# A change to a kernel

A Trainium2 kernel in raw Bass. Each change is traced through the code before it is run; then its result is given, and at the end why.

## The inputs

From the reference program:

~~~python
kernel_name = 'mk_decoder_preln_d2_seqx_r8_105e98'
~~~

The reference program's inputs, by name, type and shape:

~~~text
x: float32 [16, 128, 256]
ctx_1024: float32 [16, 128, 128]
mask_BxS2_bf1: bool [16, 128]
L0_attn_Wqkv: float32 [768, 256]
L0_attn_Wout: float32 [256, 256]
L0_xattn_Wq: float32 [256, 2048]
L0_xattn_Wk: float32 [128, 2048]
L0_xattn_Wv: float32 [128, 2048]
L0_xattn_Wo: float32 [2048, 256]
L0_xattn_gq: float32 [128]
L0_xattn_gk: float32 [128]
L0_ffn_router_weight: float32 [8, 256]
L0_ffn_sh_gate: float32 [1024, 256]
L0_ffn_sh_up: float32 [1024, 256]
L0_ffn_sh_down: float32 [256, 1024]
L0_ffn_r_gate: float32 [128, 256]
L0_ffn_r_up: float32 [128, 256]
L0_ffn_r_down: float32 [256, 128]
L1_attn_Wq: float32 [256, 256]
L1_attn_bq: float32 [256]
L1_attn_Wk: float32 [256, 64]
L1_attn_bk: float32 [64]
L1_attn_Wv: float32 [256, 64]
L1_attn_bv: float32 [64]
L1_attn_Wo: float32 [256, 256]
L1_attn_bo: float32 [256]
L1_xattn_Wq: float32 [256, 2048]
L1_xattn_Wk: float32 [128, 1024]
L1_xattn_Wv: float32 [128, 1024]
L1_xattn_Wo: float32 [2048, 256]
L1_ffn_gate_w: float32 [1024, 256]
L1_ffn_up_w: float32 [1024, 256]
L1_ffn_down_w: float32 [256, 1024]
~~~

## The kernel

This version passes the check below. Parts that the changes do not touch are left out, as marked.

~~~python
import numpy as np
import concourse.bass as bass
from concourse import mybir
from contextlib import ExitStack
F32 = mybir.dt.float32
BF16 = mybir.dt.bfloat16
F32R = mybir.dt.float32r
I32 = mybir.dt.int32
HIGH_BITS = -(1 << 12)
ALU = mybir.AluOpType
ACT = mybir.ActivationFunctionType
AX = mybir.AxisListType
P = 128
BATCHES = 16
PARTS = ((0, 0), (0, 1), (1, 0))
EMBED = 256
# ... lines 17 to 19 left out
def nonneg(count):
    return max(count, 0) if isinstance(count, int) else count
class Chain:
    def __init__(self, engine, sem, per):
        self.engine, self.sem, self.per = engine, sem, per
# ... lines 25 to 42 left out
class Core:
    def __init__(self, nc, ctx):
        self.nc, self.ctx = nc, ctx
        self.x = ctx.enter_context(nc.sbuf_tensor("x", [P, BATCHES * EMBED], F32))
        self.mean = ctx.enter_context(nc.sbuf_tensor("mean", [P, BATCHES], F32))
        self.variance = ctx.enter_context(nc.sbuf_tensor("variance", [P, BATCHES], F32))
        self.rstd = ctx.enter_context(nc.sbuf_tensor("rstd", [P, BATCHES], F32))
        self.minus_half = ctx.enter_context(nc.sbuf_tensor("minus_half", [P, BATCHES], F32))
        self.ident = ctx.enter_context(nc.sbuf_tensor("ident", [P, P], F32))
        self.ident_bf = ctx.enter_context(nc.sbuf_tensor("ident_bf", [P, P], BF16))
        self.minus_ident_bf = ctx.enter_context(nc.sbuf_tensor("minus_ident_bf", [P, P], BF16))
        self.ones_bf = ctx.enter_context(nc.sbuf_tensor("ones_bf", [P, P], BF16))
        self.ones = ctx.enter_context(nc.sbuf_tensor("ones", [P, P], F32))
        self.gains = ctx.enter_context(nc.sbuf_tensor("gains", [P, 2], F32))
        self.least_scale = ctx.enter_context(nc.sbuf_tensor("least_scale", [P, 1], F32))
        self.grouped_columns = ctx.enter_context(nc.sbuf_tensor("grouped_columns", [P, 3 * EC + 8], F32))
        self.grouped_row = ctx.enter_context(nc.sbuf_tensor("grouped_row", [1, EMBED], F32))
        self.mask = ctx.enter_context(nc.sbuf_tensor("mask", [P, BATCHES], mybir.dt.uint8))
        self.constants_loaded = ctx.enter_context(nc.semaphore("constants_loaded"))
        self.region = [ctx.enter_context(nc.sbuf_tensor("weights_even", [P, 10240], F32)), None]
        self.banks = [ctx.enter_context(nc.psum_tensor(f"bank{n}", [P, 512], F32)) for n in range(8)]
        self.semaphores = [[ctx.enter_context(nc.semaphore(f"layer_{parity}_{k}")) for k in range(SEMAPHORES)]
                           for parity in ("even", "odd")]
        self.x_loaded = [ctx.enter_context(nc.semaphore(f"x_loaded_{c}")) for c in range(4)]
        self.weights_loaded = [ctx.enter_context(nc.semaphore(f"weights_loaded_{n}")) for n in range(6)]
# ... lines 68 to 71 left out
class Layer:
    def __init__(self, core, n, name, ctx):
        self.parity, self.used = n % 2, 0
        self.core, self.nc, self.name, self.ctx = core, core.nc, name, ctx
        self.h = self.sbuf("h", [P, EMBED], F32)
        self.hT = self.sbuf("hT", [P, EC, P], F32)
        self.stats = self.sbuf("stats", [P, 6], F32)
        self.passed = self.sbuf("passed", [P, 1], F32)
        self.mean_var = self.sbuf("mean_var", [P, 2], F32)
        self.h_ready = self.sem("h_ready")
        self.hT_filled = self.sem("hT_filled")
        self.hT_ready = self.sem("hT_ready")
        self.y_filled = self.sem("y_filled")
        self.x_updated = self.sem("x_updated")
        self.tail_chain = self.sem("tail_chain")
    def sbuf(self, name, shape, dtype=F32):
        return self.ctx.enter_context(self.nc.sbuf_tensor(f"{self.name}_{name}", shape, dtype))
    def sem(self, name):
        self.used += 1
        return self.core.semaphores[self.parity][self.used - 1]
    def clear_last_layers_semaphores(self, sp):
        last = [s.num for s in self.core.semaphores[1 - self.parity]]
# ... lines 94 to 127 left out
class Statistics:
    def __init__(self, layer, name, batches):
        self.core, self.batches = layer.core, batches
        self.stats = layer.sbuf(f"{name}_stats", [P, batches, 6])
        self.mean_var = layer.sbuf(f"{name}_mean_var", [P, batches, 2])
        self.stats_ready, self.mean_var_ready = layer.sem(f"{name}_stats_ready"), layer.sem(f"{name}_mean_var_ready")
        self.variance_ready, self.rstd_ready = layer.sem(f"{name}_variance_ready"), layer.sem(f"{name}_rstd_ready")
    def dve(self, dve, first, k=1):
        core, columns = self.core, slice(first, first + self.batches)
# ... lines 137 to 147 left out
    def pool_rstd(self, pool, first, k=1):
        core, columns = self.core, slice(first, first + self.batches)
# ... lines 150 to 154 left out
def setup(nc, core, x_dram, ident_dram, weights, dram):
    with ExitStack() as ctx:
        layer = Layer(core, 1, "setup", ctx)
# ... lines 158 to 162 left out
        def _(sp):
# ... lines 164 to 175 left out
        def _(pool):
# ... lines 177 to 183 left out
        def _(act):
# ... lines 185 to 188 left out
        def _(dve):
            dve.wait_ge(core.x_loaded[0], 16)
            stats.dve(dve, 0)
def load_weights(sp, core, n, dram, places=None, parts=2):
    columns = dram.shape[1]
# ... lines 194 to 203 left out
def batch_there(b):
    return not isinstance(b, int) or 0 <= b < BATCHES
def causal_attention(nc, core, dram, weights, next_weights, high_weights, low_weights):
# ... lines 207 to 209 left out
    SCALE = float(D) ** -0.5
# ... lines 211 to 214 left out
    with ExitStack() as ctx:
        layer = Layer(core, n, "causal", ctx)
        sem, sbuf = layer.sem, layer.sbuf
        region = core.region[n]
        at = 0
        def place(columns, pattern=None, **sizes):
# ... lines 221 to 246 left out
        SLICE = SPLIT_COLUMNS // BATCHES
# ... lines 248 to 280 left out
        def _(sp):
# ... lines 282 to 285 left out
        def _(pool):
# ... lines 287 to 305 left out
            def split_weights(b, s):
# ... lines 307 to 311 left out
                pool.tensor_tensor(slice_of(high_weights, b), part, slice_of(low_weights, b).bitcast(F32),
                                   ALU.subtract).then_inc(weights_split, 1)
# ... lines 314 to 326 left out
        def _(act):
# ... lines 328 to 332 left out
            def copy_headsT(b):
                act.wait_ge(headsT_filled, b + 1)
                act.wait_ge(layer.y_filled, nonneg(b))
# ... lines 336 to 365 left out
            def copy_values(b, s):
                act.wait_ge(constants_ready, 2)
                act.wait_ge(v_filled, b + 1)
                act.wait_ge(layer.y_filled, nonneg(b - 2))
# ... lines 370 to 403 left out
        def _(dve):
# ... lines 405 to 440 left out
            def update_x(b):
                dve.wait_ge(layer.y_filled, b + 1)
# ... lines 443 to 483 left out
        def _(pe):
# ... lines 485 to 549 left out
            def project_heads(b):
# ... lines 551 to 554 left out
                last.then_inc(layer.y_filled, 1)
# ... lines 556 to 602 left out
                    scores(t + 1, 1 - s, 1)
                    scores_transposed(t + 1, 1 - s, 0)
            batches(pe, step)
BLOCK = 32
FP8_MAX, LEAST_SCALE = 448.0, 1e-30
LEAST_NORMAL = 2.0 ** -6
# ... lines 609 to 619 stand in the diff
                                    core.least_scale[:, 0:1].to_broadcast([P, scratch.blocks]), ALU.mult, ALU.max)
def dve_scale(dve, core, source, scratch, step, done):
    step(dve.tensor_reduce(scratch.largest[:, :], source.rearrange("p (b k) -> p b k", k=BLOCK), AX.X,
                           ALU.max, apply_absolute_value=True))
    step(dve_block_scale(dve, core, scratch))
    step(dve.reciprocal(scratch.inverse[:, :], scratch.scale[:, :]))
    step(dve.tensor_tensor(scratch.scaled[:, :].rearrange("p (b k) -> p b k", k=BLOCK),
                           source.rearrange("p (b k) -> p b k", k=BLOCK),
                           scratch.inverse[:, :].unsqueeze(2).to_broadcast([P, scratch.blocks, BLOCK]), ALU.mult))
    step(dve.tensor_scalar(scratch.rounder[:, :].bitcast(I32), scratch.scaled[:, :].bitcast(I32), EXPONENT_BITS, None,
                           ALU.bitwise_and))
    dve.tensor_scalar(scratch.rounder[:, :], scratch.rounder[:, :], LEAST_NORMAL, ROUNDER, ALU.max, ALU.mult)\
       .then_inc(done, 1)
def pool_round(pool, scratch, out, step, done):
# ... lines 634 to 657 left out
def normed_cross_attention(nc, core, dram, next_weights, high_weights, low_weights):
# ... lines 659 to 663 left out
    with ExitStack() as ctx:
        layer = Layer(core, n, "cross1", ctx)
        sem, sbuf = layer.sem, layer.sbuf
# ... lines 667 to 678 left out
        high = [sbuf(f"high{s}", [P, EC + 1, P], F32R) for s in range(2)]
        low = [sbuf(f"low{s}", [P, EC + 1, P], F32R) for s in range(2)]
# ... lines 681 to 688 left out
        bank_q, bank_k, bank_qT, bank_kT, bank_scores, bank_probsT, bank_out, bank_y = core.banks
# ... lines 690 to 714 left out
        def _(sp):
# ... lines 716 to 728 left out
        def _(pool):
# ... lines 730 to 752 left out
            def low_context(b, s):
                pool.wait_ge(context_high, b + 1)
                pool.tensor_tensor(context_halves[s][1][:, :], context[s][:, :],
                                   context_halves[s][0][:, :].bitcast(F32), ALU.subtract).then_inc(context_low, 1)
# ... lines 757 to 773 left out
        def _(act):
# ... lines 775 to 791 left out
            def exponentials(i, x):
# ... lines 793 to 795 left out
                for j in range(PER):
                    last = act.activation(probs[x][:, j, :], bank_scores[:, j * P:(j + 1) * P], ACT.Exp,
                                          scale=q_rms[x][:, j:j + 1], bias=shift[x][:, j:j + 1],
# ... lines 799 to 804 left out
            def square_k(i):
                act.wait_ge(k_filled, i + 1)
                act.wait_ge(k_summed, nonneg(i))
                act.activation(k_squares, four(bank_k), ACT.Square, scale=float(D) ** -0.5).then_inc(k_squared, 1)
# ... lines 809 to 812 left out
            def copy_kT(i, x):
                act.wait_ge(kT_filled, i + 1)
                act.wait_ge(scores_filled, nonneg(i - 1))
                act.activation(kT[x], four(bank_kT), ACT.Copy, scale=gain[:, 0:1]).then_inc(kT_ready, 1)
# ... lines 817 to 847 left out
        def _(dve):
            def fused_lows(k):
                dve.wait_ge(fused_high, k + 1)
                dve.tensor_tensor(fused_weights(k, 1), fused_banks[k][:, :], fused_weights(k, 0).bitcast(F32),
                                  ALU.subtract).then_inc(fused_low, 1)
# ... lines 853 to 874 left out
            def make_low_heads(i, x):
                dve.wait_ge(heads_high, i + 1)
                dve.tensor_tensor(heads[x][1][:, :, :], four(bank_out), heads[x][0][:, :, :].bitcast(F32),
                                  ALU.subtract).then_inc(heads_low, 1)
# ... lines 879 to 890 left out
            def make_low(b, s):
                dve.wait_ge(high_ready, b + 1)
                dve.tensor_tensor(low[s][:, :, :], bank_kT[:, 0:EMBED + P].rearrange("p (c t) -> p c t", t=P),
                                  high[s][:, :, :].bitcast(F32), ALU.subtract).then_inc(halves_ready, 1)
# ... lines 895 to 940 left out
        def _(pe):
# ... lines 942 to 961 left out
            def add_halves(out, s, chunks, first_column, g):
                jobs = [(c, a, b) for c in chunks for a, b in PARTS]
                for k, (c, a, b) in enumerate(jobs):
                    at = first_column + c % EC * HEADS * D + g * PER * D
                    half = (high, low)[a][s]
# ... lines 967 to 1017 left out
            def add_output(i, x, b, s, g):
# ... lines 1019 to 1021 left out
                jobs = [(g * PER + j, j, a, c) for j in range(PER) for a, c in PARTS]
# ... lines 1023 to 1059 left out
INTER = 1024
GATE_UP_JOBS, TURNED_EARLY = 2 * EC * INTER // 512, 4
def gate_up_job(k):
    return k % (2 * EC) // EC, k % EC, k // (2 * EC)
def job_source(weights, k, i):
    w, c, half = gate_up_job(k)
    at = w * EC * INTER + (4 * half + i) * EMBED + c * P
    return weights[:, at:at + P]
def job_target(split, k):
    w, c, half = gate_up_job(k)
    at = w * EC * INTER + c * INTER + half * 512
    return split[:, at:at + 512]
def masked_cross_attention(nc, core, dram, next_weights, quantised_h, split):
# ... lines 1073 to 1075 left out
    BOTH = 2
# ... lines 1077 to 1079 left out
    SCALE = float(D) ** -0.5
# ... lines 1081 to 1083 left out
    with ExitStack() as ctx:
        layer = Layer(core, n, "cross4", ctx)
        sem, sbuf = layer.sem, layer.sbuf
# ... lines 1087 to 1117 left out
        SLICE = 3 * EC * 1024 // BATCHES
        scratch = [Scratch(layer, f"weights{k}", SLICE) for k in range(2)]
# ... lines 1120 to 1123 left out
        scratch_h = Scratch(layer, "h", BOTH * EMBED, (h_scaled_at, h_rounder_at))
# ... lines 1125 to 1132 left out
        bank_probsT, bank_out, bank_y = core.banks[4], core.banks[5], core.banks[6:8]
# ... lines 1134 to 1167 left out
        def _(sp):
# ... lines 1169 to 1186 left out
        def _(pool):
# ... lines 1188 to 1197 left out
            def round_h(q, part):
# ... lines 1199 to 1207 left out
                else:
                    pool.wait_ge(h_round_chain, base + 2)
                    pool.tensor_tensor(quantised_h[:, bass.ds(q * BOTH * EMBED, BOTH * EMBED)]
# ... lines 1211 to 1213 left out
                                       .to_broadcast([P, scratch_h.blocks, BLOCK]), ALU.mult).then_inc(h_rounded, 1)
            def low_context(p, s):
                pool.wait_ge(context_high, p + 1)
                pool.tensor_tensor(context_split[s][1][:, :, :], context[s][:, :, :],
                                   context_split[s][0][:, :, :].bitcast(F32), ALU.subtract).then_inc(context_low, 1)
# ... lines 1219 to 1240 left out
        def _(act):
            def normalise_h(b):
                act.wait_ge(h_shift_ready, 2 if b >= LEFT_BY_ONE else 1)
                act.wait_ge(layer.hT_filled, nonneg(b))
                act.activation(layer.h[:, :], core.batch_x(b), ACT.Identity, bias=core.column(h_shift, b),
                               scale=core.column(core.rstd, b)).then_inc(layer.h_ready, 1)
# ... lines 1247 to 1254 left out
            for k in range(FUSED):
                act.wait_ge(fused_filled, k + 1)
                act.activation(fused_weights(k, 0), core.banks[FUSED_BANKS[k]][:, :], ACT.Copy).then_inc(fused_high, 1)
# ... lines 1258 to 1266 left out
            def exponentials(i, x):
# ... lines 1268 to 1270 left out
                for j in range(JOBS):
                    last = act.activation(probs[x][:, j, :], bank_scores[x][:, j * P:(j + 1) * P], ACT.Exp,
                                          scale=SCALE, bias=shift[x][:, j:j + 1], accum_out=sums[x][:, j:j + 1])
# ... lines 1274 to 1295 left out
            def normalise(q):
                act.wait_ge(normed_shift_ready, q + 1)
                act.wait_ge(h_scaled, nonneg(q))
                for k in range(BOTH):
                    last = act.activation(normed[:, k * EMBED:(k + 1) * EMBED], core.batch_x(BOTH * q + k),
                                          ACT.Identity, bias=normed_shift[:, k:k + 1],
                                          scale=core.column(core.rstd, BOTH * q + k))
                last.then_inc(normed_ready, 1)
            def copy_late_weights(jobs):
                act.wait_ge(q_filled, GROUPS * PAIRS)
                for k in jobs:
                    act.wait_ge(turned_filled, k + 1)
                    act.activation(job_target(split[0], k), core.banks[k][:, :], ACT.Copy).then_inc(turned_high, 1)
# ... lines 1309 to 1336 left out
        def _(dve):
# ... lines 1338 to 1363 left out
            def inverse_h(q):
                dve.wait_ge(h_scale_chain, H_STEPS * q + 1)
                dve_block_scale(dve, core, scratch_h).then_inc(h_scale_chain, 1)
                dve.wait_ge(h_scale_chain, H_STEPS * q + 2)
                dve.reciprocal(scratch_h.inverse[:, :], scratch_h.scale[:, :]).then_inc(h_scale_chain, 1)
# ... lines 1369 to 1382 left out
            def make_low_hT(b, s, k):
                dve.wait_ge(high_ready, b + 1)
                dve.tensor_tensor(hT[s][1][:, :, k, :], bank_h[:, 0:EMBED].rearrange("p (c t) -> p c t", c=EC),
                                  hT[s][0][:, :, k, :].bitcast(F32), ALU.subtract).then_inc(low_ready, 1)
            for k in range(FUSED):
                dve.wait_ge(fused_high, k + 1)
                dve.tensor_tensor(fused_weights(k, 1), core.banks[FUSED_BANKS[k]][:, :],
                                  fused_weights(k, 0).bitcast(F32), ALU.subtract).then_inc(fused_low, 1)
                if k in TURNED_AFTER:
                    make_low_hT(TURNED_AFTER.index(k), 0, TURNED_AFTER.index(k))
            def make_low_heads(i, x):
                dve.wait_ge(heads_high, i + 1)
                dve.tensor_tensor(heads[x][1][:, :, :], four(bank_out), heads[x][0][:, :, :].bitcast(F32),
                                  ALU.subtract).then_inc(heads_low, 1)
# ... lines 1397 to 1476 left out
        def _(pe):
# ... lines 1478 to 1508 left out
            def project_q(i, p, s, g):
# ... lines 1510 to 1514 left out
                jobs = [(c, a, b) for c in range(EC) for a, b in PARTS]
# ... lines 1516 to 1543 left out
            def weigh_context(i, p, s, g):
# ... lines 1545 to 1548 left out
                jobs = [(k, a, b) for a, b in ((0, 0), (1, 0), (0, 1)) for k in range(BOTH)]
# ... lines 1550 to 1556 left out
            def add_output(i, x, p, s, g):
# ... lines 1558 to 1560 left out
                jobs = [(k, j, a, b) for k in range(BOTH) for j in range(PER) for a, b in PARTS]
# ... lines 1562 to 1566 left out
            def turn_late_weights(jobs):
                pe.wait_ge(slice_rounded, -(-2 * EC * INTER // SLICE))
# ... lines 1569 to 1599 left out
def gated_mlp(nc, core, dram, next_weights):
    n = 2
    INTER, EXPERTS = 1024, 8
    TILES = INTER // P + 1
    QUAD = 4
# ... lines 1605 to 1610 left out
    with ExitStack() as ctx:
        layer = Layer(core, n, "mlp", ctx)
        sem, sbuf = layer.sem, layer.sbuf
# ... lines 1614 to 1622 left out
        inner = [sbuf(f"inner{s}", [P, QUAD * P]) for s in range(2)]
# ... lines 1624 to 1627 left out
        gap, ratio, both, share, weight_half = (sbuf(f"router{k}", [P, QUAD]) for k in range(5))
        bank_h, bank_y = core.banks[0:2], core.banks[6:8]
        bank_gate, bank_up = [core.banks[2], core.banks[4]], [core.banks[3], core.banks[5]]
# ... lines 1631 to 1653 left out
        def _(sp):
# ... lines 1655 to 1657 left out
        def _(pool):
            def low_inner(i):
                pool.wait_ge(inner_high, i + 1)
                pool.wait_ge(tile_down, downs(i - 2))
                pool.tensor_tensor(halves[i % 2][1][:, :], inner[i % 2][:, :],
                                   halves[i % 2][0][:, :].bitcast(F32), ALU.subtract).then_inc(inner_low, 1)
# ... lines 1664 to 1677 left out
        def _(act):
# ... lines 1679 to 1684 left out
            def high_h(q):
                for c in range(EC):
                    act.wait_ge(layer.hT_filled, EC * q + c + 1)
                    act.wait_ge(tile_filled, TILES * q)
                    act.activation(hT[0][:, c, :], bank_h[c][:, :], ACT.Copy).then_inc(high_ready, 1)
            def tanh_of_gate(i):
                act.wait_ge(tile_filled, i + 1)
                act.wait_ge(gated_ready, nonneg(i - 1))
                act.activation(tanh[i % 2][:, :], bank_gate[i % 2][:, :], ACT.Tanh, scale=0.5).then_inc(tanh_ready, 1)
            def high_inner(i):
# ... lines 1695 to 1697 left out
                act.activation(halves[i % 2][0][:, :], inner[i % 2][:, :], ACT.Copy).then_inc(inner_high, 1)
# ... lines 1699 to 1723 left out
        def _(dve):
            share_step = Chain(dve, share_chain, 3)
            tail_step = Chain(dve, layer.tail_chain, STATISTICS_STEPS)
            def low_weights(k):
                dve.wait_ge(weights_high, k + 1)
                dve.tensor_tensor(of_tile(split_weights[1], k), of_tile(region, k),
                                  of_tile(split_weights[0], k).bitcast(F32), ALU.subtract).then_inc(weights_low, 1)
            def normalise(q, j):
# ... lines 1732 to 1735 left out
                dve.tensor_scalar(h[:, j, :], core.batch_x(b), core.column(core.mean, b), core.column(core.rstd, b),
                                  ALU.subtract, ALU.mult).then_inc(layer.h_ready, 1)
# ... lines 1738 to 1770 left out
            def add_routed(q):
                dve.wait_ge(tile_down, downs(TILES * q))
# ... lines 1773 to 1830 left out
        def _(pe):
# ... lines 1832 to 1839 left out
            def route_strips(q):
# ... lines 1841 to 1844 left out
                jobs = [(half, c) for half in range(2) for c in range(EC)]
# ... lines 1846 to 1857 left out
            def gate_and_up(i, k):
# ... lines 1859 to 1861 left out
                jobs = [(c, a, b) for c in range(EC) for a, b in PARTS]
# ... lines 1863 to 1903 left out
def grouped_attention(nc, core, dram, next_weights):
# ... lines 1905 to 1910 left out
    SCALE = float(D) ** -0.5
    VW = 2 * D
    TILE = 2 * VW
    with ExitStack() as ctx:
        layer = Layer(core, n, "grouped", ctx)
        sem, sbuf = layer.sem, layer.sbuf
# ... lines 1917 to 1920 left out
        columns = core.grouped_columns
# ... lines 1922 to 1957 left out
        def values_of(s, first, width):
            tiles = values[s].rearrange("p (i x) -> p i x", i=EC)[:, :, 0:P]
# ... lines 1960 to 1969 left out
        def _(sp):
# ... lines 1971 to 1973 left out
        def _(pool):
# ... lines 1975 to 2014 left out
        def _(act):
# ... lines 2016 to 2035 left out
            def copy_values(b, s):
                act.wait_ge(constants_ready, 2)
                act.wait_ge(v_filled, b + 1)
                act.wait_ge(layer.y_filled, nonneg(b - 2))
# ... lines 2040 to 2062 left out
            def copy_headsT(b):
                act.wait_ge(headsT_filled, b + 1)
                act.wait_ge(layer.y_filled, nonneg(b))
                act.activation(headsT[:, :, :], bank_misc[:, EMBED:2 * EMBED].rearrange("p (c t) -> p c t", c=EC),
                               ACT.Copy).then_inc(headsT_ready, 1)
            def normalise(b):
                act.wait_ge(layer.hT_filled, nonneg(b))
                act.activation(layer.h[:, :], core.batch_x(b), ACT.Identity, bias=core.column(h_shift, b),
                               scale=core.column(core.rstd, b)).then_inc(layer.h_ready, 1)
# ... lines 2072 to 2117 left out
        def _(dve):
# ... lines 2119 to 2148 left out
            def update_x(b):
                dve.wait_ge(layer.y_filled, b + 1)
# ... lines 2151 to 2185 left out
        def _(pe):
# ... lines 2187 to 2275 left out
            def project_heads(b):
# ... lines 2277 to 2280 left out
                last.then_inc(layer.y_filled, 1)
# ... lines 2282 to 2323 left out
def mx_mlp(nc, core, dram, out, quantised_h, split):
    n = 5
    TILES = INTER // P
    HALVES = INTER // 512
    WEIGHT_JOBS = 3 * EC * INTER // 512
    SCALE_STEPS = 5
    VERY_LAST, PIECES = BATCHES - 1, 2
    PIECE = INTER // HALVES // PIECES
    TILES_A_PIECE = PIECE // P
    with ExitStack() as ctx:
        layer = Layer(core, n, "mx", ctx)
        sem, sbuf = layer.sem, layer.sbuf
        raw = core.region[n % 2]
        w_down = core.region[1 - n % 2][:, 0:EC * INTER].rearrange("p (i n) -> p i n", i=TILES)
# ... lines 2338 to 2354 stand in the diff
        round_chain, inner_rounded = sem("pool_chain"), sem("inner_rounded")
        h_chain, h_scaled, h_pool_chain, h_done = sem("h_chain"), sem("h_scaled"), sem("h_pool_chain"), sem("h_done")
# ... lines 2357 to 2365 stand in the diff
        block = ctx.enter_context(nc.Block())
        def late(t):
            return QUANTISED_AHEAD + t - 2 if isinstance(t, int) and 2 <= t < 2 + BATCHES - QUANTISED_AHEAD else None
        def batches(engine, step):
            for t in range(4):
                step(t, t % 2)
# ... lines 2372 to 2377 left out
        def _(sp):
# ... lines 2379 to 2385 left out
                sp.wait_ge(stored[s], 16 * BATCHES // 2)
        @block.gpsimd
        def _(pool):
            inner_step = Chain(pool, round_chain, 2 * HALVES)
            h_step = Chain(pool, h_pool_chain, 2)
            def round_h(b):
# ... lines 2392 to 2403 stand in the diff
                    round_h(late(t))
                if batch_there(t - 1):
                    round_inner(t - 1, 1 - s)
            batches(pool, step)
        @block.scalar
        def _(act):
            def normalise(b):
                act.wait_ge(shift_ready, 1)
                act.wait_ge(h_scaled, b - QUANTISED_AHEAD)
                act.activation(normed[:, :], core.batch_x(b), ACT.Identity, bias=core.column(shift, b),
                               scale=core.column(core.rstd, b)).then_inc(normed_ready, 1)
            def fetch_h(b):
                if isinstance(b, int) and b >= QUANTISED_AHEAD:
                    act.wait_ge(h_done, b - QUANTISED_AHEAD + 1)
                act.wait_ge(layer.hT_filled, nonneg(b))
                act.activation(layer.h[:, :], batch_of(quantised_h, b), ACT.Copy).then_inc(layer.h_ready, 1)
            def turned_to_sbuf(jobs):
                for k in jobs:
                    act.wait_ge(weights_filled, k - TURNED_EARLY + 1)
                    if k < GATE_UP_JOBS:
                        act.activation(job_target(split[0], k), weight_banks[k - TURNED_EARLY][:, :], ACT.Copy)\
# ... lines 2425 to 2441 stand in the diff
                act.activation(hT[0][:, :, :], bank_h[:, 0:EMBED].rearrange("p (c t) -> p c t", c=EC), ACT.Copy)\
                   .then_inc(high_ready, 1)
# ... lines 2444 to 2452 stand in the diff
                    turned_to_sbuf(range(TURNED_EARLY, GATE_UP_JOBS))
                for j in range(HALVES):
# ... lines 2455 to 2461 stand in the diff
                if isinstance(t, int) and t == 1:
                    turned_to_sbuf(range(GATE_UP_JOBS, WEIGHT_JOBS))
                if batch_there(t):
                    copy_high(t)
                if late(t + 1) is not None:
                    normalise(late(t + 1))
# ... lines 2468 to 2471 left out
        def _(dve):
            inner_step = Chain(dve, scale_chain, SCALE_STEPS * HALVES)
# ... lines 2474 to 2484 left out
            def scale_inner(i, j):
                dve.wait_ge(inner_rounded, nonneg(i - HALVES + 1))
                dve_scale(dve, core, bank_gate[j][:, :], scratch[j], inner_step, inner_scaled)
            def round_last_half():
                dve.wait_ge(inner_scaled, HALVES * BATCHES)
                dve.wait_ge(innerT_filled, HALVES * (VERY_LAST - 1))
                for k in range(PIECES):
                    part = slice(k * PIECE, (k + 1) * PIECE)
                    blocks = slice(k * PIECE // BLOCK, (k + 1) * PIECE // BLOCK)
                    scaled, rounder = scratch[1].scaled[:, part], scratch[1].rounder[:, part]
                    dve.tensor_tensor(scaled, scaled, rounder, ALU.add).then_inc(last_chain, 1)
                    dve.wait_ge(last_chain, 2 * k + 1)
                    dve.tensor_tensor(scaled, scaled, rounder, ALU.subtract).then_inc(last_chain, 1)
                    dve.wait_ge(last_chain, 2 * k + 2)
                    dve.tensor_tensor(inner_q[VERY_LAST % 2][:, 512 + k * PIECE:512 + (k + 1) * PIECE]
                                      .rearrange("p (b k) -> p b k", k=BLOCK),
                                      scaled.rearrange("p (b k) -> p b k", k=BLOCK),
                                      scratch[1].scale[:, blocks].unsqueeze(2)
                                      .to_broadcast([P, PIECE // BLOCK, BLOCK]), ALU.mult).then_inc(last_rounded, 1)
            def make_low(b):
# ... lines 2505 to 2510 stand in the diff
                dve.tensor_tensor(result[s][:, :], bank_y[:, 0:EMBED], core.batch_x(b), ALU.add)\
                   .then_inc(result_ready, 1)
            left.dve(dve, LEFT_BY_PAIR)
            def make_low_weights():
                for k in range(TURNED_EARLY, GATE_UP_JOBS):
                    dve.wait_ge(weights_ready, k - TURNED_EARLY + 1)
                    dve.tensor_tensor(job_target(split[1], k), weight_banks[k - TURNED_EARLY][:, :],
                                      job_target(split[0], k).bitcast(F32), ALU.subtract).then_inc(weights_low, 1)
            def step(t, s):
                if isinstance(t, int) and t == 1:
# ... lines 2521 to 2524 left out
                if batch_there(t - 3) and t - 3 != VERY_LAST - 1:
                    add_to_x(t - 3, 1 - s)
                if late(t) is not None:
                    scale_h(late(t))
                if batch_there(t - 1):
                    inner_step.start(t - 1)
                    for j in range(HALVES):
                        i = HALVES * (t - 1) + j
# ... lines 2533 to 2544 stand in the diff
            def turn_weights(jobs):
                for k in jobs:
                    for i in range(4):
                        last = pe.transpose(weight_banks[k - TURNED_EARLY][:, i * P:(i + 1) * P], job_source(raw, k, i),
                                            core.ident[:, :])
                    last.then_inc(weights_filled, 1)
            def turn_down(jobs):
                for k in jobs:
                    pe.wait_ge(weights_ready, k - TURNED_EARLY - 1)
                    for i in range(4):
                        tile, c = 2 * (k - GATE_UP_JOBS) + i // EC, i % EC
                        at = 2 * EC * INTER + c * INTER + tile * P
                        last = pe.transpose(bank_turn[k % 2][:, i * P:(i + 1) * P], raw[:, at:at + P], core.ident[:, :])
                    last.then_inc(weights_filled, 1)
            turn_weights((4, 5))
            def project(b, j):
                pe.wait_ge(low_ready, b + 1)
                pe.wait_ge(scale_chain, nonneg(SCALE_STEPS * (HALVES * (b - 1) + j) + 4))
                jobs = [(c, x, y) for c in range(EC) for x, y in PARTS]
                for bank, weights in ((bank_gate[j], w_gate), (bank_up[j], w_up)):
                    for m, (c, x, y) in enumerate(jobs):
                        last = pe.matmul(bank[:, :], hT[x][:, c, :], weights[y][:, c, j * 512:(j + 1) * 512],
                                         start=(m == 0), stop=(m == len(jobs) - 1))
# ... lines 2568 to 2574 stand in the diff
                last.then_inc(innerT_filled, 1)
            def turn_h(b):
                pe.wait_ge(low_ready, nonneg(b))
                pe.wait_ge(layer.h_ready, b + 1)
# ... lines 2579 to 2597 stand in the diff
                    return range(half + TILES_A_PIECE * k, half + TILES_A_PIECE * (k + 1))
                def turn_piece(k):
                    pe.wait_ge(last_rounded, k + 1)
                    for i, m in enumerate(tiles_of(k)):
                        last = pe.transpose(last_banks[k][:, i * P:(i + 1) * P], inner_q[s][:, m * P:(m + 1) * P],
                                            core.ident[:, :])
# ... lines 2604 to 2618 stand in the diff
                    return
                for j in range(HALVES):
                    if isinstance(t, int) and t == 1 and j == 1:
                        pe.wait_ge(weights_low, GATE_UP_JOBS - TURNED_EARLY)
                    if batch_there(t - 1):
                        project(t - 1, j)
                    if batch_there(t - 2):
                        turn_inner(t - 2, s, j)
                if isinstance(t, int) and t == 1:
                    turn_down(range(GATE_UP_JOBS, WEIGHT_JOBS))
                if batch_there(t):
                    turn_h(t)
                if isinstance(t, int) and t == 0:
# ... lines 2632 to 2638 stand in the diff
    return a.reshape(*a.shape[:-1], -1, 8, 2).swapaxes(-1, -2).reshape(a.shape)
def rotary_tables(tokens, head_dim):
    f32 = np.float32
    inverse = f32(1.0) / f32(10000.0) ** (np.arange(0, head_dim, 2, dtype=f32) / f32(head_dim))
    angles = np.outer(np.arange(tokens, dtype=f32), inverse)
    angles = np.concatenate([angles, angles], axis=-1).astype(f32)
    sign = np.where(np.arange(head_dim) % 2 == 0, -1, 1).astype(f32)
# ... lines 2646 to 2668 left out
def by_inner_tile(gate, up, down):
    tiles = [slice(k, k + P) for k in range(0, gate.shape[0], P)]
# ... lines 2671 to 2691 left out
        core = Core(nc, ctx)
# ... lines 2693 to 2733 left out
~~~

## The check

Each version is built for the chip and then run in the instruction-level simulator with its race detector on. The run must end, and the outputs must be finite and agree with the reference within bounds. A version can fail by a data race, a semaphore race, a deadlock, NaN or inf, wrong values, a read of memory that it has not written, or a refusal by the build. The simulator fills memory that was never written with NaN and refuses most reads of bytes that still belong to an earlier tile.

## Change 1, to the kernel above

~~~diff
--- before.py
+++ after.py
@@ -609,11 +609,11 @@
 ROUNDER = 1.5 * 2.0 ** 20
 EXPONENT_BITS = 0x7F800000
 class Scratch:
-    def __init__(self, layer, name, columns, places=None):
+    def __init__(self, layer, name, columns, places=None, largest=None):
         blocks = columns // BLOCK
         self.columns, self.blocks = columns, blocks
-        self.largest, self.scale, self.inverse = (layer.sbuf(f"{name}_{x}", [P, blocks])
-                                                  for x in ("largest", "scale", "inverse"))
+        self.largest = layer.sbuf(f"{name}_largest", [P, blocks]) if largest is None else largest
+        self.scale, self.inverse = (layer.sbuf(f"{name}_{x}", [P, blocks]) for x in ("scale", "inverse"))
         self.scaled, self.rounder = places or (layer.sbuf(f"{name}_{x}", [P, columns]) for x in ("scaled", "rounder"))
 def dve_block_scale(dve, core, scratch):
     return dve.scalar_tensor_tensor(scratch.scale[:, :], scratch.largest[:, :], 1.0 / FP8_MAX,
@@ -2338,17 +2338,20 @@
         w_gate, w_up = ([w[:, k * EC * INTER:(k + 1) * EC * INTER].rearrange("p (c n) -> p c n", c=EC) for w in split]
                         for k in range(2))
         hT = [sbuf(f"{name}_hT", [P, EC, P], F32R) for name in ("high", "low")]
-        scratch = [Scratch(layer, f"inner{j}", INTER // HALVES) for j in range(HALVES)]
+        banks_of_up = [core.banks[2], core.banks[4]]
+        scratch = [Scratch(layer, f"inner{j}", INTER // HALVES, largest=banks_of_up[j][:, 0:INTER // HALVES // BLOCK])
+                   for j in range(HALVES)]
         scratch_h = Scratch(layer, "h", EMBED)
         normed = sbuf("normed", [P, EMBED])
         normed_ready = sem("normed_ready")
         shift = sbuf("shift", [P, BATCHES])
         silu = [sbuf(f"silu{j}", [P, 512]) for j in range(HALVES)]
         inner_q = [sbuf(f"inner_q{s}", [P, INTER]) for s in range(2)]
-        innerT = sbuf("innerT", [P, TILES, P])
+        innerT = [sbuf(f"{half}_innerT", [P, TILES, P], F32R) for half in ("high", "low")]
+        down_split = [sbuf(f"{half}_down", [P, TILES, EMBED], F32R) for half in ("high", "low")]
         result = [sbuf(f"result{s}", [P, EMBED]) for s in range(2)]
         bank_h, bank_turn, bank_y = core.banks[0], core.banks[5:7], core.banks[7]
-        bank_gate, bank_up = [core.banks[1], core.banks[3]], [core.banks[2], core.banks[4]]
+        bank_gate, bank_up = [core.banks[1], core.banks[3]], banks_of_up
         weight_banks = [core.banks[k] for k in (5, 6, 7, 3)]
         last_banks = [bank_turn[1], bank_h]
         scale_chain, inner_scaled = sem("scale_chain"), sem("inner_scaled")
@@ -2357,9 +2360,10 @@
         weights_filled, weights_ready, weights_low = sem("weights_filled"), sem("weights_ready"), sem("weights_low")
         shift_ready, high_ready, low_ready = sem("shift_ready"), sem("high_ready"), sem("low_ready")
         half_filled, silu_ready, inner_ready = sem("half_filled"), sem("silu_ready"), sem("inner_ready")
-        innerT_filled, innerT_ready = sem("innerT_filled"), sem("innerT_ready")
+        innerT_filled, innerT_high, innerT_low = sem("innerT_filled"), sem("innerT_high"), sem("innerT_low")
+        down_low = sem("down_low")
         last_chain, last_rounded = sem("last_chain"), sem("last_rounded")
-        last_turned, last_copied = sem("last_turned"), sem("last_copied")
+        last_turned, last_high, last_low = sem("last_turned"), sem("last_high"), sem("last_low")
         result_ready = sem("result_ready")
         stored = [sem(f"stored{s}") for s in range(2)]
         left = Statistics(layer, "left", BATCHES - LEFT_BY_PAIR)
@@ -2392,12 +2396,20 @@
                 h_step.start(b - QUANTISED_AHEAD)
                 pool.wait_ge(h_scaled, b - QUANTISED_AHEAD + 1)
                 pool_round(pool, scratch_h, batch_of(quantised_h, b), h_step, h_done)
+            def low_down_weights(jobs):
+                for k in jobs:
+                    pool.wait_ge(weights_ready, GATE_UP_JOBS - TURNED_EARLY + k + 1)
+                    tiles = slice(2 * k, 2 * k + 2)
+                    pool.tensor_tensor(down_split[1][:, tiles, :], w_down[:, tiles, :],
+                                       down_split[0][:, tiles, :].bitcast(F32), ALU.subtract).then_inc(down_low, 1)
             def round_inner(b, s):
                 inner_step.start(b)
                 pool.wait_ge(innerT_filled, nonneg(HALVES * (b - 1)))
                 for j in range(HALVES if b != VERY_LAST else HALVES - 1):
                     pool.wait_ge(inner_scaled, HALVES * b + j + 1)
                     pool_round(pool, scratch[j], inner_q[s][:, j * 512:(j + 1) * 512], inner_step, inner_rounded)
+                    if isinstance(b, int) and b == 0:
+                        low_down_weights((2 * j, 2 * j + 1))
             left.pool_rstd(pool, LEFT_BY_PAIR)
             def step(t, s):
                 if late(t) is not None:
@@ -2425,17 +2437,19 @@
                            .then_inc(weights_ready, 1)
                     else:
                         m = 2 * (k - GATE_UP_JOBS)
+                        act.activation(down_split[0][:, m:m + 2, :].rearrange("p i n -> p (i n)"),
+                                       bank_turn[k % 2][:, :], ACT.Copy)
                         act.activation(w_down[:, m:m + 2, :].rearrange("p i n -> p (i n)"), bank_turn[k % 2][:, :],
                                        ACT.Copy).then_inc(weights_ready, 1)
             def silu_of_gate(i, j):
                 act.wait_ge(half_filled, i + 1)
                 act.wait_ge(inner_ready, nonneg(i - HALVES + 1))
                 act.activation(silu[j][:, :], bank_gate[j][:, :], ACT.Silu).then_inc(silu_ready, 1)
-            def copy_innerT(b, j):
+            def copy_high_innerT(b, j):
                 act.wait_ge(innerT_filled, HALVES * b + j + 1)
                 act.wait_ge(layer.y_filled, nonneg(b))
-                act.activation(innerT[:, 4 * j:4 * j + 4, :], bank_turn[j].rearrange("p (i t) -> p i t", i=4),
-                               ACT.Copy).then_inc(innerT_ready, 1)
+                act.activation(innerT[0][:, 4 * j:4 * j + 4, :], bank_turn[j].rearrange("p (i t) -> p i t", i=4),
+                               ACT.Copy).then_inc(innerT_high, 1)
             def copy_high(b):
                 act.wait_ge(layer.hT_filled, b + 1)
                 act.wait_ge(half_filled, nonneg(HALVES * b))
@@ -2444,9 +2458,9 @@
             def copy_last_piece(k):
                 act.wait_ge(last_turned, k + 1)
                 first = TILES // HALVES + TILES_A_PIECE * k
-                act.activation(innerT[:, first:first + TILES_A_PIECE, :],
+                act.activation(innerT[0][:, first:first + TILES_A_PIECE, :],
                                last_banks[k][:, 0:PIECE].rearrange("p (i t) -> p i t", t=P),
-                               ACT.Copy).then_inc(last_copied, 1)
+                               ACT.Copy).then_inc(last_high, 1)
             fetch_h(0)
             def step(t, s):
                 if isinstance(t, int) and t == 1:
@@ -2455,7 +2469,7 @@
                     if batch_there(t - 1):
                         silu_of_gate(HALVES * (t - 1) + j, j)
                     if batch_there(t - 2) and (t - 2, j) != (VERY_LAST, 1):
-                        copy_innerT(t - 2, j)
+                        copy_high_innerT(t - 2, j)
                 if t - 2 == VERY_LAST:
                     for k in range(PIECES):
                         copy_last_piece(k)
@@ -2505,6 +2519,16 @@
                 dve.wait_ge(high_ready, b + 1)
                 dve.tensor_tensor(hT[1][:, :, :], bank_h[:, 0:EMBED].rearrange("p (c t) -> p c t", c=EC),
                                   hT[0][:, :, :].bitcast(F32), ALU.subtract).then_inc(low_ready, 1)
+            def make_low_innerT(b, j):
+                dve.wait_ge(innerT_high, HALVES * b + j + 1)
+                dve.tensor_tensor(innerT[1][:, 4 * j:4 * j + 4, :], bank_turn[j].rearrange("p (i t) -> p i t", i=4),
+                                  innerT[0][:, 4 * j:4 * j + 4, :].bitcast(F32), ALU.subtract).then_inc(innerT_low, 1)
+            def make_low_last_piece(k):
+                dve.wait_ge(last_high, k + 1)
+                first = TILES // HALVES + TILES_A_PIECE * k
+                dve.tensor_tensor(innerT[1][:, first:first + TILES_A_PIECE, :],
+                                  last_banks[k][:, 0:PIECE].rearrange("p (i t) -> p i t", t=P),
+                                  innerT[0][:, first:first + TILES_A_PIECE, :].bitcast(F32), ALU.subtract)                   .then_inc(last_low, 1)
             def add_to_x(b, s):
                 dve.wait_ge(layer.y_filled, b + 1)
                 dve.wait_ge(stored[s], nonneg(16 * (b // 2) if isinstance(b, int) else (b - s) * 8))
@@ -2533,12 +2557,18 @@
                         gate(i, j)
                         if j == 1 and batch_there(t):
                             make_low(t)
+                        if batch_there(t - 2):
+                            make_low_innerT(t - 2, j)
                         scale_inner(i, j)
                     if t - 1 == VERY_LAST:
                         add_to_x(t - 2, s)
                         round_last_half()
                 elif batch_there(t):
                     make_low(t)
+                if t - 2 == VERY_LAST:
+                    make_low_innerT(VERY_LAST, 0)
+                    for k in range(PIECES):
+                        make_low_last_piece(k)
             batches(dve, step)
         @block.tensor
         def _(pe):
@@ -2568,7 +2598,7 @@
                 last.then_inc(half_filled, 1)
             def turn_inner(b, s, j):
                 pe.wait_ge(inner_rounded, HALVES * b + j + 1)
-                pe.wait_ge(innerT_ready, nonneg(HALVES * (b - 1) + j + 1))
+                pe.wait_ge(innerT_low, nonneg(HALVES * (b - 1) + j + 1))
                 for m in range(4 * j, 4 * j + 4):
                     last = pe.transpose(bank_turn[j][:, m % 4 * P:(m % 4 + 1) * P], inner_q[s][:, m * P:(m + 1) * P],
                                         core.ident[:, :])
@@ -2579,19 +2609,22 @@
                 for c in range(EC):
                     last = pe.transpose(bank_h[:, c * P:(c + 1) * P], layer.h[:, c * P:(c + 1) * P], core.ident[:, :])
                 last.then_inc(layer.hT_filled, 1)
+            def down_products(tiles, parts, first=False, last=False):
+                jobs = [(m, a, b) for m in tiles for a, b in parts]
+                for k, (m, a, b) in enumerate(jobs):
+                    product = pe.matmul(bank_y[:, 0:EMBED], innerT[a][:, m, :], down_split[b][:, m, :],
+                                        start=(first and k == 0), stop=(last and k == len(jobs) - 1))
+                return product
+            WITH_HIGH, WITH_LOW = ((0, 0), (0, 1)), ((1, 0),)
             def down(b):
                 pe.wait_ge(result_ready, nonneg(b))
-                for m in range(TILES):
-                    if m % 4 == 0:
-                        pe.wait_ge(innerT_ready, HALVES * b + m // 4 + 1)
-                    last = pe.matmul(bank_y[:, 0:EMBED], innerT[:, m, :], w_down[:, m, :],
-                                     start=(m == 0), stop=(m == TILES - 1))
-                last.then_inc(layer.y_filled, 1)
-            def down_tiles(tiles):
-                for m in tiles:
-                    last = pe.matmul(bank_y[:, 0:EMBED], innerT[:, m, :], w_down[:, m, :],
-                                     start=(m == 0), stop=(m == TILES - 1))
-                return last
+                for j in range(HALVES):
+                    tiles = range(4 * j, 4 * j + 4)
+                    pe.wait_ge(innerT_high, HALVES * b + j + 1)
+                    down_products(tiles, WITH_HIGH, first=(j == 0))
+                    pe.wait_ge(innerT_low, HALVES * b + j + 1)
+                    product = down_products(tiles, WITH_LOW, last=(j == HALVES - 1))
+                product.then_inc(layer.y_filled, 1)
             def last_batch(s):
                 half = TILES // HALVES
                 def tiles_of(k):
@@ -2604,15 +2637,18 @@
                     last.then_inc(last_turned, 1)
                 turn_inner(VERY_LAST, s, 0)
                 pe.wait_ge(result_ready, VERY_LAST)
-                pe.wait_ge(innerT_ready, HALVES * VERY_LAST + 1)
-                down_tiles(range(half // 2))
+                pe.wait_ge(innerT_high, HALVES * VERY_LAST + 1)
+                down_products(range(half), WITH_HIGH, first=True)
                 turn_piece(0)
-                down_tiles(range(half // 2, half))
+                pe.wait_ge(innerT_low, HALVES * VERY_LAST + 1)
+                down_products(range(half), WITH_LOW)
                 turn_piece(1)
                 for k in range(PIECES):
-                    pe.wait_ge(last_copied, k + 1)
-                    last = down_tiles(tiles_of(k))
-                last.then_inc(layer.y_filled, 1)
+                    pe.wait_ge(last_high, k + 1)
+                    down_products(tiles_of(k), WITH_HIGH)
+                    pe.wait_ge(last_low, k + 1)
+                    product = down_products(tiles_of(k), WITH_LOW, last=(k == PIECES - 1))
+                product.then_inc(layer.y_filled, 1)
             def step(t, s):
                 if t - 2 == VERY_LAST:
                     last_batch(s)
@@ -2632,7 +2668,7 @@
                     turn_weights((6, 7))
                 if batch_there(t - 2):
                     if isinstance(t, int) and t == 2:
-                        pe.wait_ge(weights_ready, WEIGHT_JOBS - TURNED_EARLY)
+                        pe.wait_ge(down_low, WEIGHT_JOBS - GATE_UP_JOBS)
                     down(t - 2)
             batches(pe, step)
 def evens_first(a):
~~~

### Trace

1. The hunks in order.
   - `Scratch` takes an optional `largest`.
   - In `mx_mlp`, `largest` becomes columns 0:16 of banks 2 and 4. `innerT` becomes two F32R tensors [P, 8, 128], and `down_split` adds two F32R tensors [P, 8, 256].
   - `innerT_ready` and `last_copied` go. `innerT_high`, `innerT_low`, `down_low`, `last_high` and `last_low` come.
   - Pool gains `low_down_weights`, called in `round_inner` for b == 0.
   - ACT copies each down job twice, and the innerT copies are renamed.
   - DVE gains `make_low_innerT` and `make_low_last_piece`.
   - PE: `turn_inner` waits on `innerT_low`, `down` and `last_batch` use split products, and t == 2 waits on `down_low`.

2. `largest` in PSUM. `tensor_reduce` reads `bank_gate[j]` (bank 1 or 3) and writes 16 fp32 in bank 2 or 4. That is a 4-byte write from VectorE, which the Trainium skill's PSUM page allows. `dve_block_scale` then has one PSUM tensor input, with `least_scale` in SBUF, so the one-PSUM-input rule holds. `Scratch` subscripts an AP with `[:, :]`, and APs are sliced elsewhere.
   Does GpSimd read it? `round_last_half`, the DVE copy of the rounding, needs only scaled, rounder and scale. `pool_round`'s body is left out, but a rounding has no use for the maximum.

3. Can PE overwrite `largest` while it is needed? `project(b, j)` waits `scale_chain` at 5*(2(b-1)+j)+4. The steps of a half are reduce 1, block scale 2, reciprocal 3, multiply 4, mask 5. For b=1, j=0 the wait is 4, so the step-2 read is over. For b=15, j=1 it is 5*29+4=149, the fourth step of half 29. Closed.
   In the other direction, the reduce overwrites `bank_up`, which `gate` presumably reads. The body of `gate` is left out. The reduce must already follow gate's result in `bank_gate`, and whatever orders that result also orders gate's read. ACT's printed lines read only `bank_gate`, and `weight_banks` are 5, 6, 7, 3. No other user of banks 2 or 4 is printed.

4. Down weights. GATE_UP_JOBS = 8, WEIGHT_JOBS = 12. ACT writes `down_split[0]` without an increment, then `w_down` with `weights_ready`. ScalarE is a strict FIFO by the Trainium skill's TensorE page, and the earlier loops that increment only on `last` use the same order. After job 8, `weights_ready` is 5; Pool's k=0 waits 8-4+0+1=5 and k=3 waits 8. Tiles 2k:2k+2 match m = 2(k-8).
   PE reuse: job 10 overwrites bank 5 after waiting `weights_ready` 5, which follows both reads of job 8.
   At t=2, `turn_inner(0, s, 0)` overwrites bank 5. Is job 10 read by then? `project(1, 0)` before it waits `low_ready` 2, hence ACT's `copy_high(1)`, which stands after `turned_to_sbuf(range(8, 12))`. Closed.
   Pool's subtract has all operands in SBUF and one increment per job. PE waits `down_low` 4 before `down(0)`, so all 16 low tiles, and the high tiles beneath them, are written.

5. Does Pool at t=1 block itself? With b=0 it rounds half 0, then waits `weights_ready` 5 and 6, then 7 and 8 after half 1. ACT's jobs 8 to 11 need PE `turn_down`, which needs `weights_ready` up to 6 and, earlier, `weights_low` 4 from DVE. None needs Pool's second half. The new calls take no chain step, so `round_chain` counts stand.

6. Middle trip, t=5. PE runs `project(4,0)`, `turn_inner(3,·,0)`, `project(4,1)`, `turn_inner(3,·,1)`, `turn_h(5)`, `down(3)`. `turn_inner(3,0)` waits `innerT_low` 2*2+1=5, made by DVE at t=4, and `inner_rounded` 7 from Pool's t=4.
   ACT's `copy_high_innerT(3,0)` waits `innerT_filled` 7 and `y_filled` 3, that is `down(2)` at t=4. DVE's `make_low_innerT(3,0)` waits `innerT_high` 7. Neither needs DVE's later work of t=5.
   In j=1, `make_low(5)` comes before `make_low_innerT(3,1)`. It needs `turn_h(5)`, which PE issues before `down(3)`, and ACT's `copy_high(5)`, after both innerT copies. `down(3)` then waits `innerT_high` 7 and 8 and `innerT_low` 7 and 8. DVE's next `add_to_x(3)` is at t=6. No cycle.

7. Reuse of the bytes. ACT overwrites `innerT[0]` after `y_filled` b, so `down(b-1)` has ended. DVE overwrites `innerT[1]` after `innerT_high`, which follows that wait. Bank 5 or 6 is read by ACT, then by DVE behind `innerT_high`, then rewritten by PE behind `innerT_low`; no two engines share the bank at once. The first trip, b=0, waits 0 in `turn_inner`, and step 4 covers it.

8. The tail.
   - At t=16 DVE makes lows of batch 14 (`innerT_low` 30), adds x of 14 and runs `round_last_half`.
   - At t=17 PE's `turn_inner(15, s, 0)` waits `innerT_low` 29. ACT raises `innerT_high` to 31 and DVE raises `innerT_low` to 31.
   - `turn_piece(0)` writes bank 6. Its last DVE reader, `make_low_innerT(14,1)`, gave 30, which PE awaited in `down(14)`.
   - `turn_piece(1)` writes bank 0, whose low read PE awaited through `low_ready` 16 in `project(15, ·)`.
   - Pieces cover tiles 4:6 and 6:8. DVE waits `last_high` 1 and 2, PE waits `last_low` 1 and 2.
   - DVE's tail block waits for nothing later than itself: ACT needs only PE's transposes, and those need `last_rounded`, already issued at t=16.

9. Products. `WITH_HIGH` gives (0,0) and (0,1), `WITH_LOW` gives (1,0): three products per tile. `start` is set only on tile 0's first product, `stop` on the last. The interleaved transposes go to other banks than 7, so no `first_mm` clears the sum. F32R operands are written as F32R by ACT, Pool and DVE, and the subtractions read highs through `.bitcast(F32)`. The values should match an fp32 product closely.

10. Limits. Semaphores grow by 3, from 37 named on printed lines to 40. SEMAPHORES is left out, and no printed line shows an overflow. SBUF grows by 4096 (innerT) + 16384 (down_split) - 128 bytes. The total cannot be formed, since `weights_odd` and the `split` allocation are left out. With 40960 bytes for the odd region and 32768 for split, the sum is near 206,000 of about 212,800 bytes, which fits.

11. Weighing. No fault follows from the printed lines. The riskiest new access is DVE's `largest` in PE's up banks, closed by `pe.wait_ge(scale_chain, ...+ 4)` in `project`. Next is DVE's second read of `bank_turn`, closed by the wait on `innerT_low`. What remains is space and the semaphore count, both unseen. The forecast is a pass.

Verdict before the run: it passes the check (chance of passing: 83 in 100).

### Result

The version passed the check. It also gave the right result on a Trainium2 chip.

## Why change 1 passed

A near version failed with a data race:

~~~text
PsumBankConflict: PSUM bank conflict (core 0): PE WRITE(bank7) and the earlier DVE WRITE(bank7) both use PSUM bank 7, partitions 0-31, and nothing orders them: the earlier instruction is DVE instruction #2299 and engine PE is only synchronized with DVE instructions through #2281.
Prior Instruction I-23881 : DVE TensorReduce wait:S[layer_odd_10]>=2 out=[dt.float32@bank7_set+272:[[512, 128], [1, 16]]] in=[dt.float32@bank3_set:[[512, 128], [32, 16], [1, 32]]] op=AluOpType.max axis=AxisListType.X apply_absolute_value=True  update:S[layer_odd_7]++1
[cut]
~~~

From that version to this one:

~~~diff
--- before.py
+++ after.py
@@ -2339,9 +2339,8 @@
                         for k in range(2))
         hT = [sbuf(f"{name}_hT", [P, EC, P], F32R) for name in ("high", "low")]
-        inner_blocks, after_y = INTER // HALVES // BLOCK, core.banks[7][:, EMBED:]
-        scratch = [Scratch(layer, f"inner{j}", INTER // HALVES,
-                           largest=after_y[:, j * inner_blocks:(j + 1) * inner_blocks]) for j in range(HALVES)]
-        scratch_h = Scratch(layer, "h", EMBED,
-                            largest=after_y[:, HALVES * inner_blocks:HALVES * inner_blocks + EMBED // BLOCK])
+        banks_of_up = [core.banks[2], core.banks[4]]
+        scratch = [Scratch(layer, f"inner{j}", INTER // HALVES, largest=banks_of_up[j][:, 0:INTER // HALVES // BLOCK])
+                   for j in range(HALVES)]
+        scratch_h = Scratch(layer, "h", EMBED)
         normed = sbuf("normed", [P, EMBED])
         normed_ready = sem("normed_ready")
@@ -2353,5 +2352,5 @@
         result = [sbuf(f"result{s}", [P, EMBED]) for s in range(2)]
         bank_h, bank_turn, bank_y = core.banks[0], core.banks[5:7], core.banks[7]
-        bank_gate, bank_up = [core.banks[1], core.banks[3]], [core.banks[2], core.banks[4]]
+        bank_gate, bank_up = [core.banks[1], core.banks[3]], banks_of_up
         weight_banks = [core.banks[k] for k in (5, 6, 7, 3)]
         last_banks = [bank_turn[1], bank_h]
~~~

The weakest place is the block maxima, now in PSUM: `largest=banks_of_up[j][:, 0:INTER // HALVES // BLOCK]`. DVE writes and reads them in a bank that PE rewrites. `project` is the printed PE writer of that bank, and it first runs `pe.wait_ge(scale_chain, nonneg(SCALE_STEPS * (HALVES * (b - 1) + j) + 4))`. That count is past the reduce (step 1) and `dve_block_scale` (step 2) of the same half one batch earlier.

The near version put the maxima in bank 7 behind `bank_y`, via `core.banks[7][:, EMBED:]`. The printed reduce writes at +272 = 256 + 16, reads bank 3 and waits `layer_odd_10`>=2. Counting the `sem` calls, that is `inner_rounded` and `layer_odd_7` is `scale_chain`, so it is half i = 3, batch 1, j = 1.

The PE instruction is cut from the message. It is likely `down(0)`, at the same t = 2. The message has PE synchronized only through #2281, 18 DVE instructions before the reduce, so the flagged write is likely one of the `WITH_HIGH` products of tiles 0 to 3, issued before `down(0)` waits for any `innerT_low`. Even its last DVE wait, `innerT_low` 2, is raised by `make_low_innerT(0, 1)`, which stands just before that reduce. Nothing in `down` waits for `scale_chain`.

The columns are disjoint, but by the message and the Trainium skill's PSUM page bank and quadrant decide, not address. The same reduce remains in the passing kernel, protected by the bank choice and `project`'s wait.

The trace in hindsight. The forecast was right, and step 3 decided it: its waits recount to 4 and 149.
- Step 3, "ACT's printed lines read only `bank_gate`": they also read `bank_h`, `bank_turn`, `weight_banks` and `last_banks`; none of these is bank 2 or 4.
- Step 4, "all 16 low tiles": `TILES` is 8 and four jobs write two tiles each, so it is 8 low tiles; the wait for `down_low` 4 still covers them all.
- Step 8, "ACT needs only PE's transposes": `copy_high_innerT(15, 0)` also waits `y_filled` 15, from `down(14)`, and the transpose behind it waits `inner_rounded` 31 and `innerT_low` 29. The order still closes.

Step 2 on `pool_round` and step 3 on `gate` rest on left-out bodies, and step 10's "near 206,000" is a guess. The simulator pass settles that space and semaphores sufficed. The increase from 37 to 40 named semaphores recounts. The chip run separately gave the right result.

To carry over. When a small DVE scratch moves into spare columns of a PSUM bank, check that every later PE write to that bank and quadrant is ordered past the scratch's last write and read, as by a wait on a count, and that the scratch's write is ordered after the other engines' earlier accesses there; disjoint columns do not separate the engines.
